# A change to a kernel

A Trainium2 kernel in raw Bass. Each change is traced through the code before it is run; then its result is given, and at the end why.

## The inputs

The reference program's inputs, by name, type and shape:

~~~text
x: float32 [16, 256, 2048]
ctx_4096: float32 [16, 256, 2048]
L0_xattn_Wq: float32 [512, 256]
L0_xattn_Wk: float32 [512, 256]
L0_xattn_Wv: float32 [512, 256]
L0_xattn_Wo: float32 [256, 512]
L0_xattn_bo: float32 [256]
L0_xattn_g: float32 [1, 256, 1]
L0_ffn_W_res: float32 [16, 2048]
L0_ffn_W_pre: float32 [4, 2048]
L0_ffn_W_post: float32 [4, 2048]
L0_ffn_H_res_base: float32 [4, 4]
L0_ffn_H_pre_base: float32 [4]
L0_ffn_H_post_base: float32 [4]
L0_ffn_gate: float32 [1]
L0_ffn_W_branch: float32 [512, 512]
~~~

## The kernel

This version passes the check below. Parts that the changes do not touch are left out, as marked.

~~~python
from contextlib import ExitStack
import concourse.bass as bass
from concourse import mybir
ALU = mybir.AluOpType
ACT = mybir.ActivationFunctionType
AX_X = mybir.AxisListType.X
F32 = mybir.dt.float32
F32R = mybir.dt.float32r
P = 128
BANK = 512
LN_EPS = 1e-5
NORM_FLOOR = 1e-12
STREAMS = 4
SINKHORN_ITERS = 50
SINKHORN_TAU = 0.1
RMS_EPS = 1.1920929e-07
DIM_HEAD = 64
REFRESH = 10
GROUPS = (4, 4, 4, 3, 1)
class Passed:
    def __init__(self, engine):
        self.engine, self.got = engine, {}
    def wait_ge(self, sem, value):
        if value > self.got.get(sem, 0):
            self.got[sem] = value
            self.engine.wait_ge(sem, value)
def xattn_ffn(nc, x, ctx, ctx_t, x_t, wq_t, wk_t, wv_t, wo_t, bo, g, w_maps_t, base, gate, w_branch, streams, coef_rows, bias_rows, out):
    NB, C, N = x.shape
    HID = wq_t.shape[1]
    CT = C // P
    NT = N // P
    DT = HID // P
    HEADS = HID // DIM_HEAD
    NQ = N // BANK
    PER = NT // NQ
    COLS = N // STREAMS
    KT = COLS // P
    MAPS = w_maps_t.shape[1]
    RES = STREAMS * STREAMS
    TMAX = max(GROUPS) * CT
    FIRST = [sum(GROUPS[:n]) for n in range(len(GROUPS))]
    GROUP_OF = [n for n, size in enumerate(GROUPS) for _ in range(size)]
    SCALE = DIM_HEAD ** -0.5
    PAIRS = NT // 2
    STEPS = NT + 9
    FG = DT * NQ + NT
    QB = 3
    TOK = 24
    PARTS = STREAMS + 1
    ONES = TOK * PARTS
    MIX_TILES = [[(FIRST[n] * C + at, min(TOK, size * C - at)) for at in range(0, size * C, TOK)]
                 for n, size in enumerate(GROUPS)]
    LOADS = 3
    def keys_of(b):
        return [(half, b, r, i) for r in range(DT) for half in "AB" for i in range(NQ)]
    def places_of(b):
        return keys_of(b) + [("Q", b, i) for i in range(STEPS)]
    order_of_places = [p for b in range(NB) for p in places_of(b)]
    place_ahead = dict(zip(order_of_places[1:], order_of_places))
    TAIL = ("T", NB)
    tasks = {}
    def put(place, *task):
        tasks.setdefault(place, []).append(task)
    for b in range(NB):
        keys = keys_of(b)
        if b:
            put(keys[0], "norm", b - 1)
            put(keys[3], "logits", b - 1)
        for i in range(NQ):
            put(keys[5 + i], "stat", b, i)
            put(keys[8 + 2 * i], "xmap", b, i)
        put(keys[9], "mean", b)
        for ct in range(CT):
            for i in range(NQ):
                put(keys[11 + 8 * ct + 2 * i], "center", b, ct, i)
        put(keys[12], "wq", b)
        if b + 1 < NB:
            put(keys[20], "load", b + 1)
        if b:
            put(keys[4], "pre", b - 1, 0)
            put(keys[5], "pre", b - 1, 1)
            put(keys[6], "pre", b - 1, 2)
            for ct in range(CT):
                for ph in range(6):
                    put(keys[8 + 9 * ct + ph + (ph > 2)], "y", b - 1, ct, ph)
    put(TAIL, "norm", NB - 1)
    put(TAIL, "logits", NB - 1)
    for ph in range(3):
        put(TAIL, "pre", NB - 1, ph)
    for ct in range(CT):
        for ph in range(6):
            put(TAIL, "y", NB - 1, ct, ph)
    SINK = 5 + 2 * (SINKHORN_ITERS - 1) + 2 * 5 + 3
    def spread(items, window):
        for n, task in enumerate(items):
            put(window[n * len(window) // len(items)], *task)
    starts = [order_of_places.index(keys_of(FIRST[gr] + GROUPS[gr])[4]) if gr + 1 < len(GROUPS) else len(order_of_places)
              for gr in range(len(GROUPS))]
    ends = [starts[gr] + (starts[gr + 1] - starts[gr]) * 3 // 5 for gr in range(len(GROUPS) - 1)]
    mix_number = 0
    mixes = []
    for gr in range(len(GROUPS)):
        mixes.append([("mix", mix_number + n) for n in range(len(MIX_TILES[gr]))])
        mix_number += len(MIX_TILES[gr])
    for gr in range(len(GROUPS) - 1):
        spread([("sink", gr)] * SINK, order_of_places[starts[gr]:ends[gr]])
        put(order_of_places[ends[gr]], "coefs", gr)
        last = ends[gr + 1] if gr + 2 < len(GROUPS) else len(order_of_places)
        some = order_of_places[ends[gr] + 3:last]
        spread(mixes[gr][:len(some)], some)
        left = mixes[gr][len(some):]
    for n in range(SINK):
        for task in left[n * len(left) // SINK:(n + 1) * len(left) // SINK]:
            put(TAIL, *task)
        put(TAIL, "sink", len(GROUPS) - 1)
    put(TAIL, "coefs", len(GROUPS) - 1)
    for task in mixes[-1]:
        put(TAIL, *task)
    TB = {}
    tb_at = {}
    SCALAR_READS, VECTOR_READS = {}, {}
    def use_tb(place, *name):
        TB[name] = len(TB)
        tb_at.setdefault(place, []).append(name)
        mine = SCALAR_READS if name[0] in ("fg", "pre", "y", "mix") else VECTOR_READS
        mine[name] = len(mine) + 1
    def use_tb_behind(place):
        for task in tasks.get(place, ()):
            if task[0] == "y" and task[3] == 3:
                use_tb(place, "pre", *task[1:3])
            elif task[0] == "y" and task[3] == 5:
                use_tb(place, "y", *task[1:3])
            elif task[0] == "mix":
                use_tb(place, "mix", task[1])
    for place in order_of_places:
        kind, b = place[0], place[1]
        if kind == "A":
            r, i = place[2:]
            if r >= 2 and i < 3:
                use_tb(place, "chain", b, r - 2, i)
            use_tb_behind(place)
            if r >= 1 and i >= 2:
                use_tb(place, "fg", b * FG + (r - 1) * NQ + i - 2)
        elif kind == "B":
            r, i = place[2:]
            if r >= 1 and i < 2:
                use_tb(place, "fg", b * FG + (r - 1) * NQ + i + 2)
            if r == DT - 1 and i >= 1:
                use_tb(place, "fg", b * FG + r * NQ + i - 1)
            use_tb_behind(place)
        else:
            i = place[2]
            if i < 3:
                use_tb(place, "chain", b, DT - 2, i)
            if 2 <= i < 5:
                use_tb(place, "chain", b, DT - 1, i - 2)
            if i == 0:
                use_tb(place, "fg", b * FG + DT * NQ - 1)
            if 4 <= i < NT + 4:
                use_tb(place, "fg", b * FG + DT * NQ + i - 4)
            use_tb_behind(place)
    use_tb_behind(TAIL)
    tb_names = list(TB)
    mix_tiles = [tile for tiles in MIX_TILES for tile in tiles]
    group_of_mix = [n for n, tiles in enumerate(MIX_TILES) for _ in tiles]
    stack = ExitStack()
    with stack:
        def sb(name, shape, dt=F32):
            return stack.enter_context(nc.sbuf_tensor(name, shape, dt))
        def sem(name):
            return stack.enter_context(nc.semaphore(name))
# ... lines 172 to 174 left out
        s_spill = [sem(f"s_spill{i}") for i in range(NQ)]
        s_mixld = [sem(f"s_mixld{i}") for i in range(LOADS)]
        s_coef = [sem(f"s_coef{i}") for i in range(2)]
        s_yst = [sem(f"s_yst{i}") for i in range(CT)]
# ... lines 179 to 253 left out
        y_sb = [sb(f"y_sb{i}", [P, COLS]) for i in range(CT)]
        mix_ld = [sb(f"mix_ld{i}", [P, COLS]) for i in range(LOADS)]
        mix_co = [sb(f"mix_co{i}", [P, STREAMS]) for i in range(LOADS)]
        mix_w = [sb(f"mix_w{i}", [P, TOK, STREAMS]) for i in range(LOADS)]
        mix_mask = sb("mix_mask", [P, TOK])
        mix_out = [sb(f"mix_out{i}", [P, COLS]) for i in range(2)]
        squares = sb("squares", [P, C], mybir.dt.bfloat16)
# ... lines 261 to 289 left out
        big_t = stack.enter_context(nc.psum_tensor("big", [P, 4, BANK], F32))
        big = [big_t[:, i, :] for i in range(4)]
        tb = [stack.enter_context(nc.psum_tensor(f"tb{i}", [P, BANK], F32)) for i in range(2)]
        kc_bank = stack.enter_context(nc.psum_tensor("kc_bank", [P, BANK], F32))
        misc = stack.enter_context(nc.psum_tensor("misc", [P, BANK], F32))
        x_maps = [misc[:, ct * MAPS:(ct + 1) * MAPS] for ct in range(CT)]
        on_maps = [misc[:, (CT + ct) * MAPS:(CT + ct + 1) * MAPS] for ct in range(CT)]
        def kl_count(b, dt, i):
            return (b * DT + dt) * NQ + i + 1
        def slot(b):
            return GROUP_OF[b] % 2 * TMAX + (b - FIRST[GROUP_OF[b]]) * CT
        def quarter(i):
            return slice(i * BANK, (i + 1) * BANK)
        def quarter_tiles(i):
            return slice(i * PER, (i + 1) * PER)
        def wait_read(w, n):
            name = tb_names[n]
            if name in SCALAR_READS:
                w.wait_ge(s_tba, SCALAR_READS[name])
            else:
                w.wait_ge(s_tbv, VECTOR_READS[name])
        SK_ACTS = 5 + 3 * -(-(SINKHORN_ITERS - 1) // REFRESH) + 1
        CONSTS = 11
        SK_STEPS = 3 + 1 + 4 + 1 + 3 + sum(
            6 * min(REFRESH, SINKHORN_ITERS - d) - 1 + 4 for d in range(1, SINKHORN_ITERS, REFRESH)) + 7 + 5
        def sync_program(e):
            w = Passed(e)
# ... lines 317 to 327 left out
            ]
            def load_ctx(b, i):
                if b:
                    w.wait_ge(s_ctx[i], b * 16)
                if b >= 2:
                    w.wait_ge(s_kl, kl_count(b - 2, DT - 1, NQ - 1))
                nc.sync.dma_start(ctx_sb[b % 2][:, :, quarter(i)],
                                  ctx[b].rearrange("(t p) n -> p t n", p=P)[:, :, quarter(i)]).then_inc(s_ctx[i], 16)
            def load_ctxt(b, i):
                if b:
                    w.wait_ge(s_use, (b - 1) * FG + (DT - 1) * NQ + i + 1)
                nc.sync.dma_start(ctxt[:, quarter_tiles(i), :],
                                  ctx_t[b].rearrange("(t p) c -> p t c", p=P)[:, quarter_tiles(i), :]).then_inc(s_ctxt[i], 16)
            def load_x_t(b, i):
                if b:
                    w.wait_ge(s_xm, (b - 1) * NQ + i + 1)
                nc.sync.dma_start(x_tr[:, quarter_tiles(i), :],
                                  x_t[b].rearrange("(t p) c -> p t c", p=P)[:, quarter_tiles(i), :]).then_inc(s_xt[i], 16)
            def load_x(b, i):
                if b:
                    w.wait_ge(s_x[i], b * 16)
                if b >= 2:
                    w.wait_ge(s_spill[i], (b - 1) * 16)
                    w.wait_ge(s_rst, (b - 2) * NQ + i + 1)
                    w.wait_ge(s_xp, (b - 1) * CT * 3)
                nc.sync.dma_start(x_sb[b % 2][:, :, quarter(i)],
                                  x[b].rearrange("(t p) n -> p t n", p=P)[:, :, quarter(i)]).then_inc(s_x[i], 16)
            def spill(b, i):
                w.wait_ge(s_res, (b * PAIRS + 2 * i + 2) * CT)
                nc.sync.dma_start(streams[b * C:(b + 1) * C, i, :].rearrange("(t p) n -> p t n", p=P),
                                  x_sb[b % 2][:, :, quarter(i)]).then_inc(s_spill[i], 16)
            def behind(place):
                for task in tasks.get(place, ()):
                    if task[0] == "load":
                        for i in range(NQ):
                            load_x(task[1], i)
                            load_x_t(task[1], i)
                            load_ctx(task[1], i)
                    elif task[0] == "y" and task[3] == 5:
                        b, ct = task[1:3]
                        w.wait_ge(s_tba, SCALAR_READS["y", b, ct])
                        nc.sync.dma_start(streams[b * C + ct * P:b * C + (ct + 1) * P, STREAMS, :], y_sb[ct][:]).then_inc(
                            s_yst[ct], 16)
                    elif task[0] == "coefs":
                        store_coefs(task[1])
                        for n, gr in enumerate(group_of_mix):
                            if gr == task[1] and mix_tiles[n][0] - FIRST[gr] * C < 2 * TOK:
                                load_mix(n)
                    elif task[0] == "mix":
                        n = task[1]
                        if n + 2 < len(mix_tiles) and group_of_mix[n + 2] == group_of_mix[n]:
                            load_mix(n + 2)
                        store_mix(n)
            def store_coefs(gr):
                tokens = slice(FIRST[gr] * C, (FIRST[gr] + GROUPS[gr]) * C)
                T = GROUPS[gr] * CT
                w.wait_ge(s_skd, (gr + 1) * SK_STEPS)
                if gr:
                    for i in range(2):
                        w.wait_ge(s_coef[i], gr * 16)
                nc.sync.dma_start(coef_rows[tokens].rearrange("(t p) s i -> p t s i", p=P), coef_all[:, 0:T]).then_inc(
                    s_coef[0], 16)
                nc.sync.dma_start(bias_rows[tokens].rearrange("(t p) i -> p t i", p=P), bias_all[:, 0:T]).then_inc(
                    s_coef[1], 16)
            def load_mix(n):
                first, count = mix_tiles[n]
                gr = group_of_mix[n]
                k = n % LOADS
                b = (first + count - 1) // C
                for i in range(NQ):
                    w.wait_ge(s_spill[i], (b + 1) * 16)
                for ct in range(CT):
                    w.wait_ge(s_yst[ct], (b + 1) * 16)
                for i in range(2):
                    w.wait_ge(s_coef[i], (gr + 1) * 16)
                if n >= LOADS:
                    w.wait_ge(s_tb, TB["mix", n - LOADS] + 1)
                else:
                    w.wait_ge(s_const, CONSTS)
                tokens = slice(first, first + count)
                nc.sync.dma_start(mix_ld[k][0:count * PARTS, :], streams[tokens].rearrange("c s n -> (c s) n")).then_inc(
                    s_mixld[k], 16)
                nc.sync.dma_start(mix_co[k][0:count * PARTS, :], coef_rows[tokens].rearrange("c s i -> (c s) i")).then_inc(
                    s_mixld[k], 16)
                nc.sync.dma_start(mix_w[k][ONES:ONES + 1, 0:count, :], bias_rows[tokens].rearrange("(a c) i -> a c i", a=1)
                                  ).then_inc(s_mixld[k], 16)
            def store_mix(n):
                first, count = mix_tiles[n]
                w.wait_ge(s_tba, SCALAR_READS["mix", n])
                nc.sync.dma_start(out[first:first + count].rearrange("c i n -> (c i) n"),
                                  mix_out[n % 2][0:count * STREAMS, :]).then_inc(s_out[n % 2], 16)
            first = 7
            for i in [first, *[k for k in range(len(small)) if k != first]]:
                if i == first:
                    load_ctx(0, 0)
                d, s = small[i]
                nc.sync.dma_start(d, s).then_inc(s_small[i], 16)
                if i == first:
# ... lines 426 to 431 left out
            for b in range(NB):
                for place in keys_of(b):
                    behind(place)
                for i in range(STEPS):
# ... lines 436 to 439 left out
                    behind(("Q", b, i))
            behind(TAIL)
            for i in range(2):
                w.wait_ge(s_out[i], (len(mix_tiles) + 1 - i) // 2 * 16)
            for i in range(NQ):
                w.wait_ge(s_spill[i], NB * 16)
        def tensor_program(e):
            w = Passed(e)
            def take_tb(*name):
                n = TB[name]
                if n >= 2:
                    wait_read(w, n - 2)
                return tb[n % 2]
            def key_logits(b, dt, i):
                if dt:
                    w.wait_ge(s_kexp, kl_count(b, dt - 1, i))
                else:
                    w.wait_ge(s_small[7], 16)
                    w.wait_ge(s_ctx[i], (b + 1) * 16)
                    if b and i < 2:
                        w.wait_ge(s_qsub, (b - 1) * NT + NT - 1 + i)
                    elif b:
                        w.wait_ge(s_scl, ((b - 1) * PAIRS + PAIRS - 3 + i) * 2)
                for ct in range(CT):
# ... lines 464 to 466 left out
            def key_transpose(b, dt, i):
                n = b * FG + dt * NQ + i
                bank = take_tb("fg", n)
                w.wait_ge(s_kexp, kl_count(b, dt, i))
                w.wait_ge(s_const, 2)
                for j in range(PER):
                    at = (i * PER + j) * P
                    t = nc.tensor.transpose(bank[:, j * P:(j + 1) * P], k_exp[:, at:at + P], ident[:])
                t.then_inc(s_tb, 1)
            def key_context(b, dt, i):
                n = b * FG + dt * NQ + i
                if i == 0 and dt:
                    w.wait_ge(s_kcr, b * DT + dt)
                elif i == 0 and b:
                    w.wait_ge(s_res, b * PAIRS * 2)
                if dt == 0:
# ... lines 483 to 489 left out
            def chain(b, dt, k):
                n = b * DT + dt
                bank = take_tb("chain", b, dt, k)
                if k == 0:
                    w.wait_ge(s_kcr, n + 1)
                    for j in range(CT):
                        t = nc.tensor.transpose(bank[:, j * P:(j + 1) * P], chain_raw[:, j * P:(j + 1) * P], ident[:])
                elif k == 1:
                    w.wait_ge(s_small[5], 16)
                    w.wait_ge(s_tbv, VECTOR_READS["chain", b, dt, 0])
                    for ct in range(CT):
                        t = nc.tensor.matmul(bank[:, 0:P], wv[:, ct, dt * P:(dt + 1) * P], chain_t[:, ct * P:(ct + 1) * P],
                                             start=ct == 0, stop=ct == CT - 1)
                else:
                    w.wait_ge(s_small[6], 16)
                    w.wait_ge(s_tbv, VECTOR_READS["chain", b, dt, 1])
                    t = nc.tensor.matmul(bank[:, 0:C], chain_m[:], wo[:, dt, :], start=True, stop=True)
                t.then_inc(s_tb, 1)
            def query_logits(b, i):
                n = b * NT + i
                if i >= 2:
                    w.wait_ge(s_qsub, n - 1)
                else:
                    w.wait_ge(s_kexp, kl_count(b, DT - 1, i))
                w.wait_ge(s_cent, (b + 1) * CT * NQ)
                w.wait_ge(s_wq, (b + 1) * CT)
                for ct in range(CT):
                    t = nc.tensor.matmul(big[i % 2], x_sb[b % 2][:, ct, i * P:(i + 1) * P], wqs[:, ct, :], start=ct == 0,
                                         stop=ct == CT - 1)
                t.then_inc(s_ql, 1)
            def query_transpose(b, i):
                n = b * FG + DT * NQ + i
                p = b * PAIRS + i // 2
                bank = take_tb("fg", n)
                w.wait_ge(s_qn, p + 1)
                for j in range(DT):
                    t = nc.tensor.transpose(bank[:, j * P:(j + 1) * P], q_sb[p % QB][:, i % 2, j * P:(j + 1) * P], ident[:])
                t.then_inc(s_tb, 1)
            def attention_out(b, i):
# ... lines 529 to 531 left out
                if i % 2 == 0:
                    if p < 2:
                        w.wait_ge(s_kexp, kl_count(b, DT - 1, 2 + p))
                    else:
                        w.wait_ge(s_scl, (b * PAIRS + p - 1) * 2)
                w.wait_ge(s_tba, SCALAR_READS["fg", n])
# ... lines 538 to 542 left out
            def return_pair(b, p):
                n = b * PAIRS + p
                if p:
                    w.wait_ge(s_res, n * 2)
                else:
                    w.wait_ge(s_kcr, (b + 1) * DT)
                w.wait_ge(s_scl, (n + 1) * 2)
                for ct in range(CT):
                    for j in range(2):
                        at = ct * 2 * P + j * P
                        nc.tensor.transpose(kc_bank[:, at:at + P], on[j][:, ct * P:(ct + 1) * P], ident[:])
                for j in range(2):
                    for ct in range(CT):
# ... lines 556 to 558 left out
            def maps_of_x(b, q):
                w.wait_ge(s_xt[q], (b + 1) * 16)
                if q == 0:
                    w.wait_ge(s_small[4], 16)
                    w.wait_ge(s_lg, b)
                    w.wait_ge(s_ready, 6)
                for j in range(PER):
                    for ct in range(CT):
                        t = nc.tensor.matmul(x_maps[ct], x_tr[:, q * PER + j, ct * P:(ct + 1) * P], wmap[:, q * PER + j, :],
                                             start=q == 0 and j == 0 and ct == 0, stop=False)
                t.then_inc(s_xm, 1)
            def behind(place):
                for task in tasks.get(place, ()):
                    if task[0] == "xmap":
                        maps_of_x(*task[1:])
                    elif task[0] == "y" and task[3] == 3:
                        b, ct = task[1:3]
                        bank = take_tb("pre", b, ct)
# ... lines 577 to 579 left out
                        t.then_inc(s_tb, 1)
                    elif task[0] == "y" and task[3] == 5:
                        b, ct = task[1:3]
                        bank = take_tb("y", b, ct)
# ... lines 584 to 588 left out
                        t.then_inc(s_tb, 1)
                    elif task[0] == "mix":
                        n = task[1]
                        k = n % LOADS
                        count = mix_tiles[n][1]
                        bank = take_tb("mix", n)
                        w.wait_ge(s_mixld[k], (n // LOADS + 1) * 48)
                        w.wait_ge(s_blk, n + 1)
                        weights = mix_w[k][0:ONES + 1, 0:count, :].rearrange("p c i -> p (c i)")
                        t = nc.tensor.matmul(bank[0:count * STREAMS, :], weights, mix_ld[k][0:ONES + 1, :], start=True, stop=True)
                        t.then_inc(s_tb, 1)
            w.wait_ge(s_const, 6)
# ... lines 601 to 604 left out
            for b in range(NB):
                for r in range(DT):
                    for i in range(NQ):
                        if r or not b:
                            key_logits(b, r, i)
                        if r >= 2 and i < 3:
# ... lines 611 to 623 left out
                for i in range(STEPS):
# ... lines 625 to 640 left out
                    if b + 1 < NB and i in (16, 17, 21, 23):
                        key_logits(b + 1, 0, (16, 17, 21, 23).index(i))
                    if 4 <= i < NT + 4:
                        query_transpose(b, i - 4)
                    behind(("Q", b, i))
            behind(TAIL)
        def vector_program(e):
            w = Passed(e)
# ... lines 649 to 662 left out
            def read_banks(place):
                for name in tb_at.get(place, ()):
                    if name[0] == "chain":
                        chain_bank(*name[1:])
            def chain_bank(b, dt, k):
# ... lines 668 to 671 left out
                if k == 0:
                    nc.vector.tensor_copy(chain_t[:], bank[:, 0:C]).then_inc(s_tbv, 1)
                elif k == 1:
                    w.wait_ge(s_const, 5)
                    nc.vector.tensor_tensor(chain_m[:], bank[:, 0:P], head_mask[:], ALU.mult).then_inc(s_tbv, 1)
                else:
                    if b:
                        w.wait_ge(s_use, b * FG)
                    nc.vector.tensor_tensor(merged[:, dt, :], bank[:, 0:C], bo_heads[:], ALU.add).then_inc(s_tbv, 1)
            def key_max(b, dt, i):
                w.wait_ge(s_kl, kl_count(b, dt, i))
                nc.vector.tensor_reduce(kmax[:, 1 + i:2 + i], big[i], AX_X, ALU.max).then_inc(s_kmax, 1)
            def key_max_all(b, dt):
                w.wait_ge(s_kmax, kl_count(b, dt, NQ - 1))
                n = b * DT + dt
                if n:
                    w.wait_ge(s_kexp, n * NQ)
                nc.vector.tensor_reduce(kmax[:, 0:1], kmax[:, 1:1 + NQ], AX_X, ALU.max, negate=True).then_inc(s_kneg, 1)
            def key_sum(b, dt):
                n = b * DT + dt
                w.wait_ge(s_kexp, kl_count(b, dt, NQ - 1))
                nc.vector.tensor_reduce(ksum[:, NQ:NQ + 1], ksum[:, 0:NQ], AX_X, ALU.add).then_inc(s_ksum, 1)
                w.wait_ge(s_ksum, 2 * n + 1)
                nc.vector.reciprocal(ksum[:, NQ + 1:NQ + 2], ksum[:, NQ:NQ + 1]).then_inc(s_ksum, 1)
            def context_out(b, dt):
                n = b * DT + dt
                w.wait_ge(s_use, b * FG + dt * NQ + NQ)
                w.wait_ge(s_ksum, 2 * n + 2)
                if n:
                    w.wait_ge(s_tb, TB["chain", (n - 1) // DT, (n - 1) % DT, 0] + 1)
                nc.vector.tensor_scalar(chain_raw[:], kc_bank[:, 0:C], ksum[:, NQ + 1:NQ + 2], None,
                                        ALU.mult).then_inc(s_kcr, 1)
            def quarter_stats(target, b, i):
                for ct in range(CT):
                    t = nc.vector.bn_stats(target[:, ct, i, :], x_sb[b % 2][:, ct, quarter(i)])
                return t
            def row_stats(target, source):
                for ct in range(CT):
                    t = nc.vector.bn_aggr(target[:, ct, :], source[:, ct, :, :].rearrange("p a b -> p (a b)"))
                return t
            def first_stats(b, i):
                w.wait_ge(s_x[i], (b + 1) * 16)
                quarter_stats(stats1, b, i).then_inc(s_st, 1)
            def first_mean(b):
                w.wait_ge(s_st, 7 * b + 4)
                row_stats(mv1, stats1).then_inc(s_st, 1)
                w.wait_ge(s_st, 7 * b + 5)
                if b:
                    w.wait_ge(s_n2, 6 * b)
                    w.wait_ge(s_cent, b * CT * NQ)
                    w.wait_ge(s_r1, b)
                nc.vector.tensor_scalar(neg_m1[:], mv1[:, :, 0], -1.0, None, ALU.mult).then_inc(s_st, 1)
                nc.vector.tensor_scalar(var1[:], mv1[:, :, 1], LN_EPS, None, ALU.add).then_inc(s_st, 1)
# ... lines 725 to 764 left out
            def query_max(b, i):
                w.wait_ge(s_ql, b * NT + i + 1)
                nc.vector.tensor_reduce(qmax[:, i % 2, :], big[i % 2].rearrange(heads, d=DIM_HEAD), AX_X,
                                        ALU.max).then_inc(s_qmax, 1)
            def query_subtract(b, i):
                n = b * NT + i
                p = b * PAIRS + i // 2
                w.wait_ge(s_qmax, n + 1)
                if p >= QB:
                    last = (p - QB) * 2 + 1
                    w.wait_ge(s_tb, TB["fg", last // NT * FG + DT * NQ + last % NT] + 1)
                nc.vector.tensor_tensor(q_sb[p % QB][:, i % 2, :].rearrange(heads, d=DIM_HEAD),
                                        big[i % 2].rearrange(heads, d=DIM_HEAD),
                                        qmax[:, i % 2, :].unsqueeze(2).broadcast_to([P, HEADS, DIM_HEAD]),
                                        ALU.subtract).then_inc(s_qsub, 1)
            def query_sum(b, p):
                n = b * PAIRS + p
                w.wait_ge(s_half, n + 1)
                nc.vector.tensor_reduce(qsum[:, p % 2, 0, :], qhalf[:], AX_X, ALU.add).then_inc(s_qsum, 1)
                w.wait_ge(s_qsum, 2 * n + 1)
                if n >= 2:
                    w.wait_ge(s_qn, n - 1)
                nc.vector.reciprocal(qsum[:, p % 2, 1, :], qsum[:, p % 2, 0, :]).then_inc(s_qsum, 1)
            def floor_pair(b, p):
                n = b * PAIRS + p
                w.wait_ge(s_sq, 2 * n + 2)
                if n >= 2:
                    w.wait_ge(s_rnorm, n - 1)
                nc.vector.tensor_scalar(nrm[:, p % 2, 1, :], nrm[:, p % 2, 0, :], NORM_FLOOR * NORM_FLOOR, None,
                                        ALU.max).then_inc(s_floor, 1)
# ... lines 795 to 809 left out
            def step(instruction):
                instruction.then_inc(s_skd, 1)
                skd[0] += 1
                w.wait_ge(s_skd, skd[0])
            def sinkhorn(gr):
                T = GROUPS[gr] * CT
# ... lines 816 to 822 left out
                def over_j(v):
                    return v.unsqueeze(2).broadcast_to([P, T, STREAMS, STREAMS])
                def over_i(v):
                    return v.unsqueeze(3).broadcast_to([P, T, STREAMS, STREAMS])
                def by_column(m):
                    return m.rearrange("p t i j -> p t j i")
                def over_streams(v):
                    return v.unsqueeze(2).broadcast_to([P, T, STREAMS])
                w.wait_ge(s_lg, first + GROUPS[gr])
                if gr:
                    for i in range(2):
# ... lines 834 to 860 left out
                while done < SINKHORN_ITERS:
                    w.wait_ge(s_ska, acts)
                    rounds = min(REFRESH, SINKHORN_ITERS - done)
                    for r in range(rounds):
                        if r:
                            step(nc.vector.tensor_tensor(skw, skp, over_j(skb), ALU.mult))
                        step(nc.vector.tensor_reduce(skr, skw if r else skp, AX_X, ALU.add))
                        step(nc.vector.reciprocal(ska, skr))
                        yield
# ... lines 870 to 884 left out
                flat = skp.rearrange("p t i j -> p t (i j)")
                mixed = coef_all[:, 0:T, 0:STREAMS, :]
                kept = coef_all[:, 0:T].rearrange("p t s i -> p t (s i)")[:, :, 0:RES:STREAMS + 1]
                post = coef_all[:, 0:T, STREAMS, :]
# ... lines 889 to 891 left out
                step(nc.vector.tensor_reduce(skr, skp, AX_X, ALU.add))
                step(nc.vector.tensor_tensor(mixed, skp.rearrange("p t i j -> p t j i"),
                                             r2_all[:, tiles].unsqueeze(2).unsqueeze(3).broadcast_to([P, T, STREAMS, STREAMS]),
                                             ALU.mult))
                step(nc.vector.tensor_scalar(kept, kept, 1.0, None, ALU.add))
                step(nc.vector.tensor_tensor(skr, skr, over_streams(nmur_all[:, tiles]), ALU.mult))
                step(nc.vector.tensor_tensor(bias, skr, over_streams(m1_all[:, tiles]), ALU.add))
                yield
                cols = slice(RES + STREAMS, RES + 2 * STREAMS)
# ... lines 901 to 907 left out
                yield
            def pre_weights(b, ph):
                tiles = slice(b * CT, (b + 1) * CT)
                source = lg[:, slot(b):slot(b) + CT, RES:RES + STREAMS]
                def wide(v):
                    return v.unsqueeze(2).broadcast_to([P, CT, STREAMS])
                if ph == 0:
                    w.wait_ge(s_lg, b + 1)
                    if b:
# ... lines 917 to 920 left out
                    nc.vector.tensor_tensor(pre[:], source, wide(pre_s[:, :, 0]), ALU.subtract).then_inc(s_prd, 1)
                elif ph == 1:
                    w.wait_ge(s_pre, b + 1)
                    nc.vector.tensor_reduce(pre_s[:, :, 0], pre[:], AX_X, ALU.add).then_inc(s_prd, 1)
                    w.wait_ge(s_prd, 6 * b + 3)
                    nc.vector.reciprocal(pre_s[:, :, 1], pre_s[:, :, 0]).then_inc(s_prd, 1)
                else:
                    w.wait_ge(s_prd, 6 * b + 4)
                    nc.vector.tensor_tensor(pre[:], pre[:], wide(pre_s[:, :, 1]), ALU.mult).then_inc(s_prd, 1)
                    w.wait_ge(s_prd, 6 * b + 5)
                    nc.vector.tensor_tensor(pre[:], pre[:], wide(r2_all[:, tiles]), ALU.mult).then_inc(s_prd, 1)
            running = {}
            def add_stream(b, ct, j):
                n = b * CT + ct
                w.wait_ge(s_xpa, n + 1)
                w.wait_ge(s_xp, n * 3 + j - 1)
                nc.vector.scalar_tensor_tensor(
                    out=x_pre[:], in0=x_sb[b % 2][:, ct, quarter(j)], scalar=pre[:, ct, j:j + 1], in1=x_pre[:],
                    op0=ALU.mult, op1=ALU.add).then_inc(s_xp, 1)
            def behind(place):
                for task in tasks.get(place, ()):
                    if task[0] == "norm":
                        norm_rows(task[1])
                    elif task[0] == "logits":
                        logits(task[1])
                    elif task[0] == "stat":
                        first_stats(*task[1:])
                    elif task[0] == "mean":
                        first_mean(task[1])
                    elif task[0] == "sink":
                        gr = task[1]
                        if gr not in running:
                            running[gr] = sinkhorn(gr)
                        next(running[gr], None)
                    elif task[0] == "pre":
                        pre_weights(*task[1:])
                    elif task[0] == "y" and task[3] == 1:
                        add_stream(task[1], task[2], 1)
                    elif task[0] == "y" and task[3] == 2:
                        add_stream(task[1], task[2], 2)
                        add_stream(task[1], task[2], 3)
            for b in range(NB):
                for r in range(DT):
                    for i in range(NQ):
                        place = ("A", b, r, i)
                        if i and (r or not b):
                            key_max(b, r, i - 1)
                        read_banks(place_ahead.get(place))
                        behind(place)
                    if r or not b:
                        key_max(b, r, NQ - 1)
                        key_max_all(b, r)
# ... lines 973 to 979 left out
                for i in range(STEPS):
# ... lines 981 to 994 left out
                    if b + 1 < NB and i in (17, 18, 22, 24):
                        key_max(b + 1, 0, (17, 18, 22, 24).index(i))
                    behind(place)
                if b + 1 < NB:
                    key_max_all(b + 1, 0)
            read_banks(order_of_places[-1])
            behind(TAIL)
        def scalar_program(e):
            w = Passed(e)
            def key_exp(b, dt, i):
                n = b * DT + dt
                w.wait_ge(s_kneg, n + 1)
                if n:
                    w.wait_ge(s_tb, TB["fg", b * FG + dt * NQ - NQ + i if dt else (b - 1) * FG + (DT - 1) * NQ + i] + 1)
                    w.wait_ge(s_ksum, 2 * n)
                nc.scalar.activation(k_exp[:, i * BANK:(i + 1) * BANK], big[i], ACT.Exp, bias=kmax[:, 0:1],
                                     accum_out=ksum[:, i:i + 1]).then_inc(s_kexp, 1)
            def turn(k):
                n = TB["fg", k]
                w.wait_ge(s_tb, n + 1)
                if k >= 3:
                    w.wait_ge(s_use, k - 2)
                nc.scalar.copy(turned[k % 3][:], tb[n % 2][:]).then_inc(s_tba, 1)
            def query_exp(b, p):
                n = b * PAIRS + p
                w.wait_ge(s_qsub, 2 * n + 2)
                nc.scalar.activation(q_sb[n % QB][:], q_sb[n % QB][:], ACT.Exp).then_inc(s_qexp, 1)
            def square_pair(b, p):
                n = b * PAIRS + p
                k = p % 2
                w.wait_ge(s_use, b * FG + DT * NQ + 2 * p + 2)
                if n >= 2:
                    w.wait_ge(s_floor, n - 1)
                for j in range(2):
                    if n or j:
                        w.wait_ge(s_sq, 2 * n + j)
                    nc.scalar.activation(squares[:], big[2 + k][:, j * C:(j + 1) * C], ACT.Square,
                                         accum_out=nrm[:, k, 0, j:j + 1]).then_inc(s_sq, 1)
            def scale_pair(b, p):
                n = b * PAIRS + p
                k = p % 2
                w.wait_ge(s_rnorm, n + 1)
                if n:
                    w.wait_ge(s_ret, n)
                for j in range(2):
                    nc.scalar.activation(on[j][:], big[2 + k][:, j * C:(j + 1) * C], ACT.Copy,
                                         scale=nrm[:, k, 2, j:j + 1]).then_inc(s_scl, 1)
            def center(b, ct, i):
                w.wait_ge(s_st, 7 * b + 6)
                rows = x_sb[b % 2][:, ct, quarter(i)]
                nc.scalar.activation(rows, rows, ACT.Identity, bias=neg_m1[:, ct:ct + 1]).then_inc(s_cent, 1)
            def start_pre(b, ct):
                n = b * CT + ct
                w.wait_ge(s_prd, 6 * b + 6)
                if n:
                    w.wait_ge(s_tb, TB["pre", (n - 1) // CT, (n - 1) % CT] + 1)
                nc.scalar.activation(x_pre[:], x_sb[b % 2][:, ct, quarter(0)], ACT.Identity, bias=nmur_all[:, n:n + 1],
                                     scale=pre[:, ct, 0:1]).then_inc(s_xpa, 1)
            def pre_out(b, ct):
                n = TB["pre", b, ct]
                w.wait_ge(s_tb, n + 1)
                nc.scalar.copy(pre_t[:], tb[n % 2][:]).then_inc(s_tba, 1)
            def y_out(b, ct):
                n = TB["y", b, ct]
                w.wait_ge(s_tb, n + 1)
                if b:
                    w.wait_ge(s_yst[ct], b * 16)
                nc.scalar.copy(y_sb[ct][:], tb[n % 2][:]).then_inc(s_tba, 1)
            def mix_bank(n):
                m = TB["mix", n]
                rows = mix_tiles[n][1] * STREAMS
                w.wait_ge(s_tb, m + 1)
                if n >= 2:
                    w.wait_ge(s_out[n % 2], n // 2 * 16)
                nc.scalar.copy(mix_out[n % 2][0:rows, :], tb[m % 2][0:rows, :]).then_inc(s_tba, 1)
            def sinkhorn(gr):
                T = GROUPS[gr] * CT
                skp, skw, ska, skb, skr = (a[:, 0:T] for a in (skp_all, skw_all, ska_all, skb_all, skr_all))
                post = coef_all[:, 0:T, STREAMS, :]
                def function(target, source, func, count):
                    w.wait_ge(s_skd, count)
                    nc.scalar.activation(target, source, func).then_inc(s_ska, 1)
                d = gr * SK_STEPS + 3
# ... lines 1078 to 1091 left out
                done = 1
                while done < SINKHORN_ITERS:
                    rounds = min(REFRESH, SINKHORN_ITERS - done)
                    done += rounds
                    d += 6 * rounds - 1
# ... lines 1097 to 1112 left out
            def behind(place):
                for task in tasks.get(place, ()):
                    if task[0] == "sink":
                        gr = task[1]
                        if gr not in running:
                            running[gr] = sinkhorn(gr)
                        next(running[gr], None)
                    elif task[0] == "pre" and task[2] == 0:
                        b = task[1]
                        w.wait_ge(s_prd, 6 * b + 2)
                        nc.scalar.activation(pre[:], pre[:], ACT.Exp).then_inc(s_pre, 1)
                    elif task[0] == "y" and task[3] == 0:
                        start_pre(*task[1:3])
                    elif task[0] == "y" and task[3] == 3:
                        pre_out(*task[1:3])
                    elif task[0] == "y" and task[3] == 5:
                        y_out(*task[1:3])
                    elif task[0] == "mix":
                        mix_bank(task[1])
                    elif task[0] == "center":
                        center(*task[1:])
            w.wait_ge(s_small[3], 16)
            nc.scalar.activation(gates[:, 1:2], gates[:, 0:1], ACT.Exp, scale=-1.0).then_inc(s_sig, 1)
            for b in range(NB):
# ... lines 1137 to 1148 left out
                for i in range(STEPS):
# ... lines 1150 to 1159 left out
                    behind(("Q", b, i))
            behind(TAIL)
        def pool_program(e):
            w = Passed(e)
# ... lines 1164 to 1178 left out
            nc.gpsimd.affine_select(out=mix_mask[:], in_=mix_mask[:], compare_op=ALU.is_ge, fill=0.0, base=0,
                                    pattern=[[-PARTS, TOK]], channel_multiplier=1).then_inc(s_const, 1)
            w.wait_ge(s_const, 9)
            nc.gpsimd.affine_select(out=mix_mask[:], in_=mix_mask[:], compare_op=ALU.is_ge, fill=0.0, base=PARTS - 1,
                                    pattern=[[PARTS, TOK]], channel_multiplier=-1).then_inc(s_const, 1)
            for k in range(LOADS):
                w.wait_ge(s_const, 10)
                last = nc.gpsimd.memset(mix_ld[k][:], 1.0)
            last.then_inc(s_const, 1)
            w.wait_ge(s_const, 11)
            def scale_wq(b):
                w.wait_ge(s_r1, b + 1)
                w.wait_ge(s_small[8], 16)
                if b:
                    w.wait_ge(s_ql, b * NT)
                for ct in range(CT):
                    nc.gpsimd.tensor_scalar(wqs[:, ct, :], wq[:, ct, :], r1[:, ct:ct + 1], None, ALU.mult).then_inc(s_wq, 1)
            def mix_matrix(n):
                k = n % LOADS
                w.wait_ge(s_mixld[k], (n // LOADS + 1) * 48)
                nc.gpsimd.tensor_tensor(mix_w[k][0:ONES, :, :], mix_mask[0:ONES, :].unsqueeze(2).broadcast_to([ONES, TOK, STREAMS]),
                                        mix_co[k][0:ONES, :].unsqueeze(1).broadcast_to([ONES, TOK, STREAMS]),
                                        ALU.mult).then_inc(s_blk, 1)
            def query_half(b, p):
                n = b * PAIRS + p
                exps = q_sb[n % QB].rearrange("p t (h d) -> p (t h) d", d=DIM_HEAD)
                w.wait_ge(s_qexp, n + 1)
                if n:
                    w.wait_ge(s_qsum, 2 * n - 1)
                nc.gpsimd.tensor_tensor(qhalf[:], exps[:, :, 0:DIM_HEAD // 2], exps[:, :, DIM_HEAD // 2:DIM_HEAD],
                                        ALU.add).then_inc(s_half, 1)
            def query_normalise(b, p):
                n = b * PAIRS + p
                exps = q_sb[n % QB].rearrange("p t (h d) -> p (t h) d", d=DIM_HEAD)
                w.wait_ge(s_qsum, 2 * n + 2)
                w.wait_ge(s_half, n + 1)
                nc.gpsimd.tensor_tensor(exps, exps,
                                        qsum[:, p % 2, 1, :].unsqueeze(2).broadcast_to([P, 2 * HEADS, DIM_HEAD]),
                                        ALU.mult).then_inc(s_qn, 1)
            def reciprocal_norm(b, p):
                n = b * PAIRS + p
                k = p % 2
                w.wait_ge(s_floor, n + 1)
                if n >= 2:
                    w.wait_ge(s_scl, 2 * (n - 1))
                nc.gpsimd.tensor_tensor(nrm[:, k, 2, :], nrm[:, k, 1, :], half_power[:], ALU.pow).then_inc(s_rnorm, 1)
            def behind(place):
                for task in tasks.get(place, ()):
                    b = task[1]
                    if task[0] == "norm":
                        w.wait_ge(s_n2, 6 * b + 3)
                        nc.gpsimd.tensor_tensor(r2_all[:, b * CT:(b + 1) * CT], var2[:, 0, :], half_power[:],
                                                ALU.pow).then_inc(s_r2, 1)
                        if b:
                            w.wait_ge(s_lg, b)
                        nc.gpsimd.tensor_tensor(rr[:], var2[:, 1, :], half_power[:], ALU.pow).then_inc(s_r2, 1)
                    elif task[0] == "mean":
                        w.wait_ge(s_st, 7 * b + 7)
                        nc.gpsimd.tensor_tensor(r1[:], var1[:], half_power[:], ALU.pow).then_inc(s_r1, 1)
                    elif task[0] == "mix":
                        n = task[1]
                        if n == 0 or group_of_mix[n - 1] != group_of_mix[n]:
                            mix_matrix(n)
                        if n + 1 < len(mix_tiles) and group_of_mix[n + 1] == group_of_mix[n]:
                            mix_matrix(n + 1)
                    elif task[0] == "wq":
                        scale_wq(b)
            for b in range(NB):
                for place in keys_of(b):
                    behind(place)
                for i in range(STEPS):
                    if i >= 8 and i % 2 == 0 and i < NT + 8:
                        reciprocal_norm(b, (i - 8) // 2)
                    if i >= 3 and i % 2 and i < NT + 3:
                        query_normalise(b, (i - 3) // 2)
                    if i >= 2 and i % 2 == 0 and i < NT + 2:
                        query_half(b, (i - 2) // 2)
                    behind(("Q", b, i))
            behind(TAIL)
        nc.scalar.preload_act_table_set("natural_log_exp_and_others")
        block = stack.enter_context(nc.Block())
        @block.sync
        def _(e):
            sync_program(e)
        @block.tensor
        def _(e):
            tensor_program(e)
        @block.vector
        def _(e):
            vector_program(e)
        @block.scalar
        def _(e):
            scalar_program(e)
        @block.gpsimd
        def _(e):
            pool_program(e)
def kernel(x, ctx_4096, L0_xattn_Wq, L0_xattn_Wk, L0_xattn_Wv, L0_xattn_Wo, L0_xattn_bo, L0_xattn_g, L0_ffn_W_res,
           L0_ffn_W_pre, L0_ffn_W_post, L0_ffn_H_res_base, L0_ffn_H_pre_base, L0_ffn_H_post_base, L0_ffn_gate,
           L0_ffn_W_branch):
    import numpy as np
    import concourse.bacc as bacc
    from concourse.bass_utils import run_bass_kernel_spmd
    host = {
        "x": x,
        "ctx": ctx_4096,
        "ctx_t": np.swapaxes(ctx_4096, 1, 2),
        "x_t": np.swapaxes(x, 1, 2),
        "wq_t": np.transpose(L0_xattn_Wq),
        "wk_t": np.transpose(L0_xattn_Wk),
        "wv_t": np.transpose(L0_xattn_Wv),
# ... lines 1289 to 1298 left out
    for name, a in host.items():
        a = np.ascontiguousarray(a)
        arrays[f"in_{name}"] = a
        aps.append(nc.dram_tensor(f"in_{name}", a.shape, mybir.dt.from_np(a.dtype), kind="ExternalInput").ap())
    shape = tuple(x.shape)
    tokens, cols = shape[0] * shape[1], shape[2] // STREAMS
    for name, dims in (("streams", (tokens, STREAMS + 1, cols)), ("coef_rows", (tokens, STREAMS + 1, STREAMS)),
                       ("bias_rows", (tokens, STREAMS))):
        aps.append(nc.dram_tensor(name, dims, F32, kind="Internal").ap())
    out = nc.dram_tensor("out_0", shape, F32, kind="ExternalOutput").ap()
    aps.append(out.rearrange("b c (i n) -> (b c) i n", i=STREAMS))
    xattn_ffn(nc, *aps)
    r = run_bass_kernel_spmd(nc, [arrays], core_ids=[0])
    return r.results[0]["out_0"]
~~~

## The check

Each version is built for the chip and then run in the instruction-level simulator with its race detector on. The run must end, and the outputs must be finite and agree with the reference within bounds. A version can fail by a data race, a semaphore race, a deadlock, NaN or inf, wrong values, a read of memory that it has not written, or a refusal by the build. The simulator fills memory that was never written with NaN and refuses most reads of bytes that still belong to an earlier tile.

## Change 1, to the kernel above

~~~diff
--- before.py
+++ after.py
@@ -16,7 +16,7 @@
 RMS_EPS = 1.1920929e-07
 DIM_HEAD = 64
 REFRESH = 10
-GROUPS = (4, 4, 4, 3, 1)
+GROUPS = (4, 4, 4, 2, 2)
 class Passed:
     def __init__(self, engine):
         self.engine, self.got = engine, {}
@@ -50,7 +50,7 @@
     ONES = TOK * PARTS
     MIX_TILES = [[(FIRST[n] * C + at, min(TOK, size * C - at)) for at in range(0, size * C, TOK)]
                  for n, size in enumerate(GROUPS)]
-    LOADS = 3
+    LOADS, AHEAD = 6, 4
     def keys_of(b):
         return [(half, b, r, i) for r in range(DT) for half in "AB" for i in range(NQ)]
     def places_of(b):
@@ -67,7 +67,7 @@
             put(keys[0], "norm", b - 1)
             put(keys[3], "logits", b - 1)
         for i in range(NQ):
-            put(keys[5 + i], "stat", b, i)
+            put(keys[4 + i], "stat", b, i)
             put(keys[8 + 2 * i], "xmap", b, i)
         put(keys[9], "mean", b)
         for ct in range(CT):
@@ -75,14 +75,14 @@
                 put(keys[11 + 8 * ct + 2 * i], "center", b, ct, i)
         put(keys[12], "wq", b)
         if b + 1 < NB:
-            put(keys[20], "load", b + 1)
+            put(keys[25], "load", b + 1)
         if b:
             put(keys[4], "pre", b - 1, 0)
             put(keys[5], "pre", b - 1, 1)
             put(keys[6], "pre", b - 1, 2)
             for ct in range(CT):
                 for ph in range(6):
-                    put(keys[8 + 9 * ct + ph + (ph > 2)], "y", b - 1, ct, ph)
+                    put(keys[((10, 12, 13, 14, 15, 16), (18, 20, 21, 22, 23, 24))[ct][ph]], "y", b - 1, ct, ph)
     put(TAIL, "norm", NB - 1)
     put(TAIL, "logits", NB - 1)
     for ph in range(3):
@@ -91,31 +91,54 @@
         for ph in range(6):
             put(TAIL, "y", NB - 1, ct, ph)
     SINK = 5 + 2 * (SINKHORN_ITERS - 1) + 2 * 5 + 3
-    def spread(items, window):
-        for n, task in enumerate(items):
-            put(window[n * len(window) // len(items)], *task)
-    starts = [order_of_places.index(keys_of(FIRST[gr] + GROUPS[gr])[4]) if gr + 1 < len(GROUPS) else len(order_of_places)
-              for gr in range(len(GROUPS))]
-    ends = [starts[gr] + (starts[gr + 1] - starts[gr]) * 3 // 5 for gr in range(len(GROUPS) - 1)]
-    mix_number = 0
-    mixes = []
-    for gr in range(len(GROUPS)):
-        mixes.append([("mix", mix_number + n) for n in range(len(MIX_TILES[gr]))])
-        mix_number += len(MIX_TILES[gr])
-    for gr in range(len(GROUPS) - 1):
-        spread([("sink", gr)] * SINK, order_of_places[starts[gr]:ends[gr]])
-        put(order_of_places[ends[gr]], "coefs", gr)
-        last = ends[gr + 1] if gr + 2 < len(GROUPS) else len(order_of_places)
-        some = order_of_places[ends[gr] + 3:last]
-        spread(mixes[gr][:len(some)], some)
-        left = mixes[gr][len(some):]
+    LAST = len(GROUPS) - 1
+    PACE = 6
+    starts = [order_of_places.index(keys_of(FIRST[gr] + GROUPS[gr])[4]) for gr in range(LAST)] + [len(order_of_places)]
+    ready = []
+    for gr in range(LAST):
+        free = [place for place in order_of_places[starts[gr]:starts[gr + 1] - 8] if place[0] != "A"]
+        free = free[:SINK * 8 // 7]
+        for n in range(SINK):
+            put(free[n * len(free) // SINK], "sink", gr)
+        end = order_of_places.index(free[-1])
+        put(order_of_places[end + 1], "coefs", gr)
+        ready.append((end + 1, len(MIX_TILES[gr])))
+    loaded = made = mixed = known = 0
+    def put_loads(place):
+        nonlocal loaded
+        while loaded < min(known, mixed + AHEAD):
+            put(place, "mixload", loaded)
+            loaded += 1
+    def put_mix(place):
+        nonlocal made, mixed
+        while made < min(mixed + 2, loaded):
+            put(place, "matrix", made)
+            made += 1
+        put(place, "mix", mixed)
+        mixed += 1
+        put_loads(place)
+    since = 0
+    for at, place in enumerate(order_of_places):
+        if ready and ready[0][0] <= at:
+            known += ready.pop(0)[1]
+            put_loads(place)
+            since = min(since, PACE - 6)
+        since += 1
+        if mixed < loaded and since >= PACE:
+            put_mix(place)
+            since = 0
+    known += sum(count for _, count in ready)
+    put_loads(TAIL)
+    left = known - mixed
     for n in range(SINK):
-        for task in left[n * len(left) // SINK:(n + 1) * len(left) // SINK]:
-            put(TAIL, *task)
-        put(TAIL, "sink", len(GROUPS) - 1)
-    put(TAIL, "coefs", len(GROUPS) - 1)
-    for task in mixes[-1]:
-        put(TAIL, *task)
+        for _ in range((n + 1) * left // SINK - n * left // SINK):
+            put_mix(TAIL)
+        put(TAIL, "sink", LAST)
+    put(TAIL, "coefs", LAST)
+    known += len(MIX_TILES[LAST])
+    put_loads(TAIL)
+    for _ in MIX_TILES[LAST]:
+        put_mix(TAIL)
     TB = {}
     tb_at = {}
     SCALAR_READS, VECTOR_READS = {}, {}
@@ -370,14 +393,10 @@
                             s_yst[ct], 16)
                     elif task[0] == "coefs":
                         store_coefs(task[1])
-                        for n, gr in enumerate(group_of_mix):
-                            if gr == task[1] and mix_tiles[n][0] - FIRST[gr] * C < 2 * TOK:
-                                load_mix(n)
+                    elif task[0] == "mixload":
+                        load_mix(task[1])
                     elif task[0] == "mix":
-                        n = task[1]
-                        if n + 2 < len(mix_tiles) and group_of_mix[n + 2] == group_of_mix[n]:
-                            load_mix(n + 2)
-                        store_mix(n)
+                        store_mix(task[1])
             def store_coefs(gr):
                 tokens = slice(FIRST[gr] * C, (FIRST[gr] + GROUPS[gr]) * C)
                 T = GROUPS[gr] * CT
@@ -1235,12 +1254,8 @@
                     elif task[0] == "mean":
                         w.wait_ge(s_st, 7 * b + 7)
                         nc.gpsimd.tensor_tensor(r1[:], var1[:], half_power[:], ALU.pow).then_inc(s_r1, 1)
-                    elif task[0] == "mix":
-                        n = task[1]
-                        if n == 0 or group_of_mix[n - 1] != group_of_mix[n]:
-                            mix_matrix(n)
-                        if n + 1 < len(mix_tiles) and group_of_mix[n + 1] == group_of_mix[n]:
-                            mix_matrix(n + 1)
+                    elif task[0] == "matrix":
+                        mix_matrix(task[1])
                     elif task[0] == "wq":
                         scale_wq(b)
             for b in range(NB):
~~~

### Trace

**1. The diff, hunk by hunk.**
- `GROUPS` becomes (4,4,4,2,2): `FIRST`, `GROUP_OF`, `slot`, `MIX_TILES` and `coef_all` widths.
- `LOADS, AHEAD = 6, 4`: six `mix_ld`, `mix_co`, `mix_w` and `s_mixld`.
- "stat" moves to `keys[4 + i]`, "load" to `keys[25]`, and the "y" phases to 10,12..16 and 18,20..24.
- New placement of "sink", "coefs", "mixload", "matrix" and "mix".
- Sync takes "mixload" and stores on "mix"; Pool takes "matrix".

**2. Sizes.** `GROUPS` sums to 16, so NB=16. The two-row "y" table gives CT=2, C=256. Four `big` banks suggest NQ=4, N=2048, NT=16, STEPS=25, COLS=512. `keys[25]` needs DT of 4, so a batch has 32+25=57 places, 912 in all. TMAX stays 8, so no group buffer changes size.

**3. Do the logits of a new group overwrite rows still in use?** Group 4 (b=14,15) shares slot parity with group 2. `logits(14)` is put at keys_of(15)[3]. Group 2's sinks lie from 12\*57+4=688 to below 802-8=794; keys_of(15)[3] is 858. Group 3 starts at 802. `free` holds about 78 non-A places there for 116 sinks, so one or two go to a place; `n * len(free) // SINK` ends at index len-1. All generator steps of group 2 precede 858 in the vector queue. Closed by `starts[gr + 1] - 8`.

**4. Are coefficients stored before the loads that read them?** `put(order_of_places[end + 1], "coefs", gr)` runs before `put_loads` at that place, so the list has coefs, then mixload. `store_coefs` waits `(gr + 1) * SK_STEPS`; `load_mix` waits `s_coef[i]` at `(gr+1)*16`. Groups wait for their predecessor's `gr * 16` before the next store, so those increments do not mix.

**5. The counters by hand.** Group 0 starts at 232 and uses 132 non-A places, ready near 416. There known=43, and mixloads 0..3 are put. Six places on, `put_mix` puts matrix 0, matrix 1, mix 0 and mixload 4. The next puts matrix 2, mix 1, mixload 5. The next puts mix 2 and mixload 6, which waits for `TB["mix", 0]+1`. A middle trip, mix 40: mixload 44 is limited by known until group 1 is ready near 644, but by then only about 38 are mixed, so known has become 86. In the tail, known is 43+43+43+22=151, then 173. `ready` is emptied in the loop because the last entry is at most 904. Every matrix needs `made < loaded`, so it follows its load in list order.

**6. Can slot reuse race?** Load n writes slot n%6 after `s_tb` shows matmul n-6 finished. That matmul waited `s_blk` n-5, so Pool had finished reading `mix_co`. Pool writes `mix_w` rows 0..119 for tile n only after 48 more on `s_mixld[k]`. Three DMAs share that semaphore, but the wait is for all 48, and the next generation is issued only after the matmul which waited for them. The Trainium skill's DMA page warns about two in-flight DMAs sharing a semaphore; here no partial count is waited for.

**7. Are unwritten rows read?** `mix_matrix` reads all 120 rows of `mix_co`, while a short tile loads fewer. Groups of 1024 tokens give 43 tiles, the last with 16; groups of 512 give 22, the last with 8. The first use of slots 0..5 is by tiles 0..5, all 24 tokens, 120 rows. Later short tiles see old finite rows, and the mask gives zero weight to rows beyond 5\*count for columns below count. Row 120 of `mix_ld` is 1.0 from `memset(mix_ld[k][:], 1.0)`, looping over all six. Only the last memset increments; the GPSIMD page states that each core serves its own partitions in instruction order, and completion joins all eight cores. Bias row 120 of `mix_w` is read only for 0:count. Closed.

**8. Does a load wait become ambiguous?** Tiles of group 4 with b=14 wait `s_spill[i]` at 240 in TAIL, after spill 15 has been placed. Could spill 15's increments meet it before spill 14 lands? In the earlier grouping, group 3 covered b=14: `starts[3]`=859, `ends[3]`=890, 19 mixes before TAIL, and tile 21, the first ending in b=14, was loaded by mix 19 in TAIL. That is the same wait after the same spill. What issues each spill lies in left-out sync and residual lines, which the change does not touch. For b up to 13, an earlier `load_x` has already waited for that count (`load_x(15)` waits 224). `s_yst` is ordered because `y_out` waits `b * 16` before the next store can go.

**9. Moved "y" and "load".** Load b+1 overwrites the x buffer of b-1. The last add for b-1 is at keys[21], before 25, and `w.wait_ge(s_xp, (b - 1) * CT * 3)` with b+1 demands them all. Centering of b, also at keys[25], uses the other parity. `load_x_t` waits on xmap, at keys[14] or earlier. `pre_t` is rewritten at 22 after the y matmul at 16, both in PE order, covered by `s_tb` of "pre". `x_pre` restart at 18 waits for "pre" at 14.

**10. Moved "stat".** `first_stats` at keys[4..7] still precedes the mean at keys[9], and `s_st` counts 7b+4 stay right. Its `stats1` was last read a batch earlier, before a same-queue wait of 7b+5. The x load was issued at keys[25] of the previous batch. Closed.

**11. Bank rotation.** "y" phase 5 now falls on keys[16] and [24], A places with a chain bank. With a mix there, the order is chain, y, mix. Mix waits for the chain read, which vector makes at the next place after `key_max(b, r, 0)`; its logits precede the chain on PE. Vector's tasks at the A place include no sink, so no cycle appears. `use_tb_behind` and each engine's `behind` walk the same list. Scalar's left-out loop must copy in that order; mixes already stood at A places.

**12. Deadlock through sync.** `store_mix(n)` precedes mixload n+4; matrix n+1 needs load n+1, put at least two mixes earlier. Of the mixes, load n+4 waits only on matmul n-2. No cycle.

**13. Space.** Growth is 3\*(2048+16+384)=7344 bytes per partition. Estimating the large buffers: x and ctx 64 KiB, `ctxt` and `x_tr` 32, `k_exp` 8, `turned` 6, `q_sb` 12, weights about 30, mix buffers about 18, the rest near 25. That is about 195 KiB against about 208. Declarations are left out, so the exact total cannot be formed. Three extra semaphores stay below the 256 on the core, of which some are reserved, on the names printed.

**14. Weighing.** No certain fault was found. The riskiest new access is the six-slot reload of `mix_ld`/`mix_w`, closed by `w.wait_ge(s_tb, TB["mix", n - LOADS] + 1)`. Remaining doubt is space and left-out queue order. The version is expected to pass.

Verdict before the run: it passes the check (chance of passing: 82 in 100).

### Result

The version passed the check.

## Why change 1 passed

A near version deadlocked:

~~~text
DeadlockException: Deadlock detected!
simulate(): machine quiescent with 46 timeline(s) still parked — deadlock:
  core 0 I-10302: parked on SemWait { wait: SyncWait { sync_type: semaphore, id: 153, ant_name: Some("s_tba"), wait_mode: sem_ge_imm, wait_value: Some(566), wait_reg: None }, receive_overhead_ns: 29 }
  core 0 I-1233: parked on SemWait { wait: SyncWait { sync_type: semaphore, id: 152, ant_name: Some("s_tb"), wait_mode: sem_ge_imm, wait_value: Some(844), wait_reg: None }, receive_overhead_ns: 0 }
[cut]
~~~

From that version to this one (the hunks that bear on the fault; 2 others are left out):

~~~diff
--- before.py
+++ after.py
@@ -106,21 +103,41 @@
         end = order_of_places.index(free[-1])
         put(order_of_places[end + 1], "coefs", gr)
-        ready.append((end + 6, mixes[gr]))
-    waiting, since = [], 0
+        ready.append((end + 1, len(MIX_TILES[gr])))
+    loaded = made = mixed = known = 0
+    def put_loads(place):
+        nonlocal loaded
+        while loaded < min(known, mixed + AHEAD):
+            put(place, "mixload", loaded)
+            loaded += 1
+    def put_mix(place):
+        nonlocal made, mixed
+        while made < min(mixed + 2, loaded):
+            put(place, "matrix", made)
+            made += 1
+        put(place, "mix", mixed)
+        mixed += 1
+        put_loads(place)
+    since = 0
     for at, place in enumerate(order_of_places):
-        while ready and ready[0][0] <= at:
-            waiting += ready.pop(0)[1]
+        if ready and ready[0][0] <= at:
+            known += ready.pop(0)[1]
+            put_loads(place)
+            since = min(since, PACE - 6)
         since += 1
-        if waiting and since >= PACE:
-            put(place, *waiting.pop(0))
+        if mixed < loaded and since >= PACE:
+            put_mix(place)
             since = 0
-    waiting += [task for _, tiles in ready for task in tiles]
+    known += sum(count for _, count in ready)
+    put_loads(TAIL)
+    left = known - mixed
     for n in range(SINK):
-        for task in waiting[n * len(waiting) // SINK:(n + 1) * len(waiting) // SINK]:
-            put(TAIL, *task)
+        for _ in range((n + 1) * left // SINK - n * left // SINK):
+            put_mix(TAIL)
         put(TAIL, "sink", LAST)
     put(TAIL, "coefs", LAST)
-    for task in mixes[LAST]:
-        put(TAIL, *task)
+    known += len(MIX_TILES[LAST])
+    put_loads(TAIL)
+    for _ in MIX_TILES[LAST]:
+        put_mix(TAIL)
     TB = {}
     tb_at = {}
@@ -377,12 +394,8 @@
                     elif task[0] == "coefs":
                         store_coefs(task[1])
-                        for n, gr in enumerate(group_of_mix):
-                            if gr == task[1] and mix_tiles[n][0] - FIRST[gr] * C < AHEAD * TOK:
-                                load_mix(n)
+                    elif task[0] == "mixload":
+                        load_mix(task[1])
                     elif task[0] == "mix":
-                        n = task[1]
-                        if n + AHEAD < len(mix_tiles) and group_of_mix[n + AHEAD] == group_of_mix[n]:
-                            load_mix(n + AHEAD)
-                        store_mix(n)
+                        store_mix(task[1])
             def store_coefs(gr):
                 tokens = slice(FIRST[gr] * C, (FIRST[gr] + GROUPS[gr]) * C)
~~~

The risky place is the first load of a new group, because sync issues loads in list order while mixes of the previous group are still owed. `load_mix(n)` waits for `TB["mix", n - LOADS] + 1`. The passing version places it by `while loaded < min(known, mixed + AHEAD)`. With `LOADS, AHEAD = 6, 4`, mix n-4 is already placed, so mix n-6 and its store stand ahead of load n.

The near version loaded a group's first four tiles at "coefs", whatever mixes were owed. Recounted with the other placements as printed, `coefs` of group 2 is at place 794, when mixes 0..61 are placed. Load 86 waits for mix 80, placed at 905, and `TB["mix", 80] + 1` comes to 844, the printed `s_tb` value. Store 62 is behind that load on sync. Scalar's mix 64 needs store 62 through `w.wait_ge(s_out[n % 2], n // 2 * 16)`, and `SCALAR_READS["mix", 64]` is 566, the printed `s_tba` value. So mix 80 can never run. The message does not name queues; that I-1233 is sync's load 86 and I-10302 a waiter on mix 64's read is likely. The deciding rule, a FIFO wait on work that needs a later entry of the same queue, comes from the code, and the two values match it.

On a chip. No chip run of this version is shown, and a pass in the simulator leaves that open.

The trace in hindsight. The forecast was right. Step 12 decided it: the store of mix n precedes mixload n+4, and the only mix that load waits for is matmul n-2 (its other waits are on spills, y stores and coefficients). Step 5 supplied the counter order, and step 6 the slot reuse.

Step 5 is false in "ready near 416": the 132nd non-A place from 232 is 419, so the group is ready at 420. It is also false in "Six places on": the first mix is at 425, five places on. Its "near 644" is 648; 38 mixed by then is right.

Step 12 is false in "put at least two mixes earlier": `put_loads` places mixloads 0..3, and in TAIL 151..154, with no mix between them and the matrices of mixes 0 and 151. This is harmless, since loads are on sync and matrices on Pool, and each matrix still follows its load in list order.

Step 8 rested on left-out sync and residual lines, step 11 on the left-out scalar loop, and step 13 on an estimated total. The pass settles that the version builds within space and that those orders hold in the simulator.

To carry over. When loads are prefetched across a group boundary on an in-order queue, take the first loads of each new group and check that the mix each one waits for, and every store that mix needs, are placed ahead of it. Do this for the group with the largest backlog, since group 1 has only mixes 38 to 42 owed at its `coefs`, while group 2 starts with 24 owed and group 3 with 49.
